# A change to a kernel

A Trainium2 kernel in raw Bass. Each change is traced through the code before it is run; then its result is given, and at the end why.

## The kernel

This version passes the check below. Parts that the changes do not touch are left out, as marked.

~~~python
from contextlib import ExitStack
import numpy as np
import concourse.bass as bass
from concourse import mybir
F32 = mybir.dt.float32
BF16 = mybir.dt.bfloat16
I32 = mybir.dt.int32
ALU = mybir.AluOpType
ACT = mybir.ActivationFunctionType
AX = mybir.AxisListType
B, S, D = 8, 256, 128
P = 128
T = B * S // P
C = 4
CT = T // C
CW = CT * P
BC = CW // S
NH = 4
HD = D // NH
R = B * NH
E = 8
FK = 4
GH = 2
NA = 16
AD = 8
NP = B * NA
CUT = 2 * P + P
QG = P // AD
OW = 32
HW = 64
OG = P // OW
SETS = -(-NP // 3)
SLOTS = NP // OG
RING = 3
AHEAD = 4
NEG = -1.0e30
LN_EPS = 1e-5
COLS = {}
C_CUT = T // 2
C_PARTS = (range(0, C_CUT), range(C_CUT, T))
C_TILES = [len(part) for part in C_PARTS]
C_PART_SLOTS = [n + E - 1 for n in C_TILES]
C_PART_GROUPS = [-(-n // CT) for n in C_PART_SLOTS]
C_SLOTS = sum(C_PART_SLOTS)
C_GROUPS = sum(C_PART_GROUPS)
# ... lines 46 to 52 stand in the diff
FIRST_SLOT = [sum(F_SLOTS[:p]) for p in range(len(PARTS) + 1)]
FIRST_GROUP = [sum(F_GROUPS[:p]) for p in range(len(PARTS) + 1)]
MAX_SLOTS = max(C_PART_SLOTS + F_SLOTS)
def _pack_columns():
    at = 0
    for name, width in (("bw", 1), ("bk", 1), ("bu", 1), ("bg", 1), ("bv", 1), ("bd", 1), ("b1", E * FK),
                        ("gq", 8), ("gk", 8), ("gv", 8), ("gbias", 1), ("thr", 1), ("rms", HD), ("bo", D),
                        ("waffT", E), ("gateT", E), ("b2", D), ("prio", E), ("one_row", 1), ("half", 2), ("head", NH)):
        COLS[name] = (at, width)
        at += width
    return at
NCOLS = _pack_columns()
CONST = {"ident": (0, P), "neg_ji": (P, P), "neg_ij": (2 * P, P), "before": (3 * P, 2 * S), "after": (3 * P + 2 * S, 2 * S),
         "earlier": (3 * P + 4 * S, P), "tile_sizes": (4 * P + 4 * S, T),
         "slot": (4 * P + 4 * S + T, MAX_SLOTS)}
NCONST = CONST["slot"][0] + MAX_SLOTS
def build(nc, x, ctx_in, ctxT_in, small_in, const_in, wp_in, wu_in, wo_in, w1_in, w2_in, lw_in, aw_in, sel_in, w12_in, w3_in, out):
    es = ExitStack()
    with es:
        def sb(name, shape, dt=F32):
            return es.enter_context(nc.sbuf_tensor(name, shape, dt))
        def sem(name):
            return es.enter_context(nc.semaphore(name))
        X = sb("X", [P, T, D])
        XN = sb("XN", [P, T, D])
        XNT = [sb(f"XNT{i}", [P, T * P]) for i in range(2)]
        small = sb("small", [P, NCOLS])
        const = sb("const", [P, NCONST])
        ctxT = sb("ctxT", [P, T * P])
        ones = sb("ones", [P, P])
        ident_b = sb("ident_b", [P, P], BF16)
        neg_ji_b = sb("neg_ji_b", [P, P], BF16)
        neg_ij_b = sb("neg_ij_b", [P, P], BF16)
        warm = sb("warm", [P, 512], BF16)
        wp = sb("wp", [P, 3 * D])
# ... lines 88 to 100 left out
        offset = sb("offset", [P, T])
        power = sb("power", [P, 2])
        scan_room = sb("scan_room", [P, 5, 2 * CW])
        gate, tnh, decay, drive, state = (scan_room[:, i, :].rearrange("p (n c) -> p n c", n=2) for i in range(5))
        zpad = sb("zpad", [P, 2, 68 * B])
# ... lines 106 to 186 left out
        f_rows = sb("f_rows", [P, TOP, T], I32)
# ... lines 188 to 208 left out
        f_back_rows = w_room[:, E * FK * P:].rearrange("p (j t d) -> p j t d", j=TOP, d=P)
# ... lines 210 to 224 left out
        v_d = nc.dram_tensor("v_rows", (B, 2, P, D), F32, kind="Internal").ap()
# ... lines 226 to 229 left out
        f_xg_d = [nc.dram_tensor(f"part_rows{h}", (F_SLOTS[h] * P, D), F32, kind="Internal").ap() for h in range(len(PARTS))]
        f_y_d = [nc.dram_tensor(f"part_outputs{h}", (F_SLOTS[h] * P, D), F32, kind="Internal").ap() for h in range(len(PARTS))]
        def problems(rows):
            return rows.rearrange("i p (g d) -> (i p g) d", d=AD).rearrange("(n p) d -> p n d", p=P)
# ... lines 234 to 252 left out
        s_out = sem("s_out")
# ... lines 254 to 324 left out
        token_back = [sem(f"token_back{c}") for c in range(C)]
# ... lines 326 to 330 left out
        d_turn = sem("d_turn")
        d_add = sem("d_add")
        e_fill = sem("e_fill")
        e_kv = sem("e_kv")
        e_kvc = sem("e_kvc")
        e_kvd = sem("e_kvd")
        e_va = sem("e_va")
        e_kt = sem("e_kt")
        e_ktc = sem("e_ktc")
        e_turn = sem("e_turn")
        e_turned = sem("e_turned")
        e_i = sem("e_i")
        e_max = sem("e_max")
        e_j = sem("e_j")
        e_p = sem("e_p")
        e_causal = sem("e_causal")
        e_rec = sem("e_rec")
        e_read = sem("e_read")
        e_o = sem("e_o")
        e_od = [sem(f"e_od{i}") for i in range(2)]
        e_ot = [sem(f"e_ot{i}") for i in range(2)]
        e_add = sem("e_add")
        s_w12 = sem("s_w12")
        s_w3 = sem("s_w3")
        f_zero = sem("f_zero")
        f_top = sem("f_top")
        f_d = sem("f_d")
        f_ex = sem("f_ex")
        f_sorted = sem("f_sorted")
        f_expert = sem("f_expert")
        f_sent = [sem(f"f_sent{h}") for h in range(len(PARTS))]
        f_w = sem("f_w")
        f_h = sem("f_h")
        f_silu = sem("f_silu")
        f_mul = sem("f_mul")
# ... lines 366 to 371 stand in the diff
        D_OUT = (ps[1], ps[5])
        KEYS_AHEAD = 3
        D_AT = {of: 3 * C + n for n, of in enumerate(((3, 0), (3, 1), (4, 0), (3, 2), (4, 1), (3, 3), (4, 2), (4, 3)))}
        D_TURN_BANK = {of: ps[3 if of in ((4, 2), (4, 3)) else 0] for of in D_AT}
        KEY_BLOCKS, QUERY_BLOCKS = 4 * C, 4 * C
        KEYS_OF = {"scan 0": range(0, 2), "scan 1": range(2, 4), "out 0": range(4, 6), "out 1": range(6, 11), "turn": range(11, 12),
                   "scan 3": range(12, 14), "last": range(14, 16)}
        KEY_AT = {k: k + 4 * (k >= 12) + 4 * (k >= 14) for k in range(KEY_BLOCKS)}
        QUERY_AT = {(c, q): 4 * c + q + (12, 14, 16, 16)[c] for c in range(C) for q in range(4)}
        G_BANK = 2
        KV_BANK = (4, 3, 6, 5)
        DECAY_BANK, SCORE_BANK = (2, 3, 0), (4, 5, 1)
        EARLY = 2
        ROUTE_BANK = ((6, 7), (6, 7), (4, 5), (4, 5))
        BASE_SLOT = C_SLOTS - 10
        def chunk_behind(b):
            c = (b - 3) // 2
            return c if b % 2 == 1 and 0 <= c < EARLY else None
        def set_at(step, offset):
            return step - offset if 0 <= step - offset < SETS else None
        def problems_of(u):
            return range(3 * u, min(3 * u + 3, NP))
        def last_set(m):
            return (OG * m + OG - 1) // 3
        def slot_at(step, offset):
            for m in range(SLOTS):
                if step == last_set(m) + offset:
                    return m
            return None
        def batch_at(step, offset):
            for b in range(B):
                if step == last_set(NA // OG * (b + 1) - 1) + offset[b == B - 1]:
                    return b
            return None
        AT_T, AT_J, AT_PV, AT_GROUP = 2, 5, 6, 7
        AT_OUT, AT_Y, AT_STATS, AT_NORM, AT_XT, AT_GATE = (9, 11), (9, 11), (9, 11), (10, 12), (10, 13), (11, 14)
        AT_TOP, AT_SECOND, AT_PLACE, AT_MOVE, AT_PICK, AT_SEND, AT_TABLE = (11, 14), (12, 15), (13, 16), (14, 17), (15, 18), (15, 18), (16, 19)
        SLOT_START = [SETS + AT_PV + SLOT_DELAY + FIRST_SLOT[h] + h for h in range(len(PARTS))]
        LAST = SLOT_START[-1] + F_SLOTS[-1] + 1
        def chunk_at(step, offset):
# ... lines 412 to 419 stand in the diff
            for h, start in enumerate(SLOT_START):
                if 0 <= step - behind - start < F_SLOTS[h]:
                    return h, step - behind - start
            return None
        def turn_at(step):
            for h, start in enumerate(SLOT_START):
                g, left = divmod(step - start + 3, CT)
                if step == start - 1:
                    return h, 0
                if left == 0 and 0 < g < F_GROUPS[h]:
                    return h, g
            return None
        def group_tiles(h, g):
            return g * CT, min((g + 1) * CT, F_SLOTS[h])
        def loads_of(h, g):
            return 1 + sum(g < n for n in F_GROUPS[:h]) + (g < C_GROUPS)
        def c_place(n):
            h = int(n >= C_PART_SLOTS[0])
            m = n - h * C_PART_SLOTS[0]
            return h * C_PART_GROUPS[0] + m // CT, m % CT
        def c_part(g):
            h = int(g >= C_PART_GROUPS[0])
            return h, g - h * C_PART_GROUPS[0]
        def c_slots(g):
            h, k = c_part(g)
            n0 = h * C_PART_SLOTS[0]
            return range(n0 + k * CT, n0 + min((k + 1) * CT, C_PART_SLOTS[h]))
        def c_rows_of(g):
            at = c_slots(g)[0] % (RING * 3 * CUT // D)
            return xg[:, at:at + len(c_slots(g)), :]
        def c_dram(room, g):
            h, k = c_part(g)
            return room[h][k * CT * P:(k * CT + len(c_slots(g))) * P].rearrange("(t p) d -> p t d", p=P)
        def part_and_group(n):
            h = max(h for h in range(len(PARTS)) if FIRST_GROUP[h] <= n)
# ... lines 455 to 462 left out
        for step in range(LAST):
            for kind, which in (("t", slot_at(step, AT_T)), ("pv", slot_at(step, AT_PV)), ("group", slot_at(step, AT_GROUP)),
                                ("out", batch_at(step, AT_OUT)), ("gate", chunk_at(step, AT_GATE)), ("route", part_at(step, AT_PLACE)),
                                ("slots", turn_at(step)), ("y", batch_at(step, AT_Y)), ("norm", chunk_at(step, AT_XT))):
                if which is not None:
                    fills.append((kind, which))
        fill_of = {f: n for n, f in enumerate(fills)}
        by_dve = ("t", "group", "y", "gate", "route")
        def fill_bank(f):
            return ps[6 + f % 2]
        def read_count(f):
            mine = fills[f][0] in by_dve
            return sum((kind in by_dve) == mine for kind, _ in fills[:f + 1])
        def wait_read(eng, f):
            eng.wait_ge(e_read if fills[f][0] in by_dve else e_turned, read_count(f))
        block = es.enter_context(nc.Block())
        @block.sync
        def _(sp):
            def load_x(k, tiles):
                sp.dma_start(X[:, tiles, :], x.rearrange("(t p) d -> p t d", p=P)[:, tiles, :]).then_inc(s_x[k], 16)
# ... lines 483 to 500 left out
            for h in range(len(PARTS)):
                sp.dma_start(f_xg_d[h].rearrange("(t p) d -> p t d", p=P), zero_row.unsqueeze(1).to_broadcast([P, F_SLOTS[h], P])).then_inc(f_zero, 16)
            sp.dma_start(lw[:], lw_in).then_inc(s_lw, 16)
            for b in range(B):
# ... lines 505 to 518 left out
            sp.wait_ge(e_kvd, 16 * B)
            for b in range(B):
                sp.dma_start(Va[:, b * 2 * NA:(b + 1) * 2 * NA, 0:AD], problems(v_d[b])).then_inc(e_va, 16)
            for g in range(C_GROUPS):
                sp.wait_ge(c_yc, g + 1)
                sp.dma_start(c_dram(y_d, g),
                             yg[:, g % C, 0:len(c_slots(g)) * P].rearrange("p (t d) -> p t d", d=D)).then_inc(slot_stored[g], 16)
            sp.wait_ge(d_add, C)
            sp.dma_start(w12, w12_in).then_inc(s_w12, 16)
            sp.wait_ge(e_kt, KEY_AT[KEY_BLOCKS - 1] + 1)
            sp.dma_start(w3, w3_in).then_inc(s_w3, 16)
            def load_slots(h):
                sp.wait_ge(f_sent[h], 16 * TOP * len(PARTS[h]))
                if h == 0:
                    sp.wait_ge(e_j, SETS // 2 + 1)
                else:
                    sp.wait_ge(e_j, SETS)
                    sp.wait_ge(e_turn, fill_of["slots", (h - 1, F_GROUPS[h - 1] - 1)] + 1)
                for g in range(F_GROUPS[h]):
                    t0, t1 = group_tiles(h, g)
                    sp.dma_start(slot_rows_of(h, g), f_xg_d[h][t0 * P:t1 * P].rearrange("(t p) d -> p t d", p=P)).then_inc(slot_load[g], 16)
            for b in range(B):
                if b == B - 1:
                    load_slots(0)
                sp.wait_ge(e_o, NA // OG * (b + 1))
                sp.dma_start(problems(o_d[2 * b:2 * b + 2]), Os[:, b % 2]).then_inc(e_od[b % 2], 16)
                sp.wait_ge(e_od[b % 2], 16 * (b // 2 + 1))
                if b >= 2:
                    sp.wait_ge(e_turn, fill_of["out", b - 2] + 1)
                sp.dma_start(Otm[:, b % 2], o_d[2 * b:2 * b + 2].rearrange("i p d -> p i d")).then_inc(e_ot[b % 2], 16)
            for n in range(FIRST_GROUP[-1]):
                if n + 2 in FIRST_GROUP[1:-1]:
                    load_slots(FIRST_GROUP.index(n + 2))
                h, g = part_and_group(n)
                t0, t1 = group_tiles(h, g)
                sp.wait_ge(f_yc, n + 1)
# ... lines 555 to 564 stand in the diff
            pool.memset(power[:, 0:1], -0.5)
            pool.memset(power[:, 1:2], 0.5).then_inc(pool_seq, 1)
            pool.memset(gz[:], 0.0).then_inc(c_gz, 1)
            pool.memset(zpad[:], 0.0)
            pool.memset(zero_row, 0.0)
            pool.memset(first_max_of[:], 0.0)
            pool.memset(warm[:], 1.0)
            pool.memset(v_room[:, T * NH * (HD + 1):T * NH * (HD + 1) + HW], 0.0)
            pool.memset(vaug[:, :, :, HD:HD + 1], 1.0).then_inc(pool_const, 1)
            ln_count = [0]
            def rstd_of(c):
                ln_count[0] += 1
                pool.wait_ge(var_ready, ln_count[0])
                t0, t1 = c * CT, (c + 1) * CT
                pool.tensor_tensor(rstd[:, t0:t1], vareps[:, t0:t1], power[:, 0:1].to_broadcast([P, CT]), ALU.pow).then_inc(rstd_ready, 1)
            pool.wait_ge(pool_seq, 1)
            pool.wait_ge(s_small, 16)
            pow_count = [0]
            def scale_and_offset(c):
                ln_count[0] += 1
                pow_count[0] += 1
                pool.wait_ge(var_ready, ln_count[0])
                t0, t1 = c * CT, (c + 1) * CT
                pool.tensor_tensor(rstd[:, t0:t1], vareps[:, t0:t1], power[:, 0:1].to_broadcast([P, CT]), ALU.pow).then_inc(a_pow, 1)
                pool.wait_ge(a_pow, pow_count[0])
                pool.tensor_tensor(offset[:, t0:t1], neg_mean[:, t0:t1], rstd[:, t0:t1], ALU.mult).then_inc(rstd_ready, 1)
            for c in range(C):
                scale_and_offset(c)
            for c in range(C):
                pool.wait_ge(xn_ready, c + 1)
                if c < 2:
                    pool.wait_ge(s_x[c], 16)
                ch = X[:, c * CT:(c + 1) * CT, :]
                pool.tensor_tensor(ch, ch, col("bo").unsqueeze(1).to_broadcast([P, CT, D]), ALU.add).then_inc(a_bias, 1)
            pool.tensor_tensor(gkv[:], col("gk"), col("gv"), ALU.add).then_inc(pool_seq, 1)
            pool.wait_ge(pool_seq, 2)
            for n, g in enumerate((col("gq"), gkv[:])):
                z = zpad[:, n, :].rearrange("p (b s) -> p b s", s=68)
                for k in range(2):
                    last = pool.tensor_copy(z[:, :, 32 * k:32 * k + 4],
                                            g[:, 4 * k:4 * k + 4].unsqueeze(1).to_broadcast([P, B, 4]))
# ... lines 606 to 626 left out
            for b in range(B):
                if b + KEYS_AHEAD < B:
                    spread_keys(b + KEYS_AHEAD)
                if b == B - 1:
# ... lines 631 to 638 left out
            for h, part in enumerate(C_PARTS):
                pool.wait_ge(c_rows, h + 1)
                for t in part:
                    pool.indirect_dma_start(out=xg_d[h], out_offset=bass.IndirectOffsetOnAxis(ap=to_row[:, t:t + 1], axis=0),
                                            in_=XN[:, t, :], in_offset=None).then_inc(c_sent[h], 16)
# ... lines 644 to 652 left out
            def fetch_tokens(c, which):
                for t in which:
                    t += c * CT
                    pool.indirect_dma_start(out=XN[:, t, :], out_offset=None, in_=y_d[int(t >= C_CUT)],
                                            in_offset=bass.IndirectOffsetOnAxis(ap=from_row[:, t:t + 1], axis=0)).then_inc(token_back[c], 16)
            pool.wait_ge(c_zrow, 16 * (1 + len(C_PARTS)))
            pool.wait_ge(c_split, len(C_PARTS))
            for h, part in enumerate(C_PARTS):
                pool.wait_ge(c_sent[h], 16 * C_TILES[h])
                for t in part:
                    pool.indirect_dma_start(out=XN[:, t, :], out_offset=None, in_=others_d,
                                            in_offset=bass.IndirectOffsetOnAxis(ap=e_row[:, t:t + 1], axis=0)).then_inc(token_back[t // CT], 16)
# ... lines 665 to 670 left out
                rstd_of(c)
            slots_are_stored(1)
            pool.wait_ge(c_badd, C)
            fetch_tokens(early, range(CT))
            fetch_tokens(early + 1, range(CT))
            rstd_of(0)
            scale_and_offset(2)
            rstd_of(1)
            scale_and_offset(3)
            rstd_of(2)
            rstd_of(3)
            for step in range(LAST):
                v = set_at(step, AT_J)
                if v is not None:
                    pool.wait_ge(e_p, v + 1)
                    for n in problems_of(v):
                        cells = pT[:, v % RING, n % 3, :].rearrange("p (a c) -> p a c", c=P)[:, 0::2, :]
                        last = pool.affine_select(cells, cells, [[0, 2], [1, P]], ALU.is_ge, 0.0, base=0, channel_multiplier=-1)
                    last.then_inc(e_causal, 1)
                c = chunk_at(step, AT_STATS)
                if c is not None:
                    rstd_of(c)
                for i in range(T):
                    h = part_at(step - i, AT_SEND)
                    if h is not None and i < len(PARTS[h]):
                        if i == 0:
                            pool.wait_ge(f_zero, 16 * len(PARTS))
                            pool.wait_ge(f_sorted, h + 1)
                        t = PARTS[h].start + i
                        for j in range(TOP):
                            pool.indirect_dma_start(out=f_xg_d[h], out_offset=bass.IndirectOffsetOnAxis(ap=f_rows[:, j, t:t + 1], axis=0),
                                                    in_=XN[:, t, :], in_offset=None).then_inc(f_sent[h], 16)
            for h, part in enumerate(PARTS):
                for g in range(F_GROUPS[h]):
                    pool.wait_ge(slot_stored[g], 16 * loads_of(h, g))
# ... lines 706 to 712 stand in the diff
            ln_count = [0]
            def copy_xnt(layer):
                def one(c):
                    n = ln_count[0]
                    act.wait_ge(xnt_turned, n + 1)
                    act.activation(XNT[layer % 2][:, c * CW:(c + 1) * CW], ps[n % 2][:], ACT.Copy).then_inc(xnt_ready, 1)
                    ln_count[0] += 1
                return one
            def apply_norm(c):
                ln_applied[0] += 1
                act.wait_ge(rstd_ready, ln_applied[0])
                for t in range(c * CT, (c + 1) * CT):
                    last = act.activation(XN[:, t, :], X[:, t, :], ACT.Identity, bias=offset[:, t:t + 1], scale=rstd[:, t:t + 1])
                last.then_inc(xn_ready, 1)
            def copy_front(layer, c):
                act.wait_ge(xnt_turned, layer * C + c + 1)
                act.activation(XNT[layer][:, c * CW:(c + 1) * CW], A_TURN[:], ACT.Copy).then_inc(xnt_ready, 1)
            def a_sigmoid(c):
                act.wait_ge(a_proj, 3 * c + 1)
                if c >= 2:
                    act.wait_ge(a_shrink, c - 1)
                act.activation(gate[:, c % 2, :], ps[A_BANK[c % 2][0]][:], ACT.Sigmoid, bias=col("bw")).then_inc(a_gate, 1)
            def a_tanh(c):
                act.wait_ge(a_proj, 3 * c + 2)
                act.activation(tnh[:, c % 2, :], ps[A_BANK[c % 2][1]][:], ACT.Tanh, bias=col("bk")).then_inc(a_gate, 1)
            def a_add_one(c):
                act.wait_ge(a_shrink, c + 1)
                act.activation(decay[:, c % 2, :], decay[:, c % 2, :], ACT.Identity, bias=1.0).then_inc(a_decay, 1)
            ln_applied = [0]
            act.wait_ge(s_small, 16)
            act.wait_ge(c_gz, 1)
            for e in range(E):
                last = act.activation(gz[:, e, :, e], small[:, COLS["b1"][0] + FK * e:COLS["b1"][0] + FK * e + FK], ACT.Gelu)
            last.then_inc(c_gb, 1)
            act.wait_ge(pool_seq, 1)
# ... lines 748 to 777 left out
            for b in range(B // 2):
# ... lines 779 to 781 left out
            for b in range(B // 2, B):
# ... lines 783 to 807 left out
            copy_values(B - 1)
# ... lines 809 to 848 left out
            def d_apply(c):
                act.wait_ge(rstd_ready, D_AT[3, c] + 1)
                act.wait_ge(c_acc, c + 1)
                for t in range(c * CT, (c + 1) * CT):
                    last = act.activation(XN[:, t, :], X[:, t, :], ACT.Identity, bias=offset[:, t:t + 1], scale=rstd[:, t:t + 1])
# ... lines 854 to 859 left out
            def d_gates(c):
                if c >= 2:
                    act.wait_ge(d_scan, c - 1)
                for k, (dst, func, bias) in enumerate(((gate, ACT.Sigmoid, "bg"), (tnh, ACT.Tanh, "bv"), (state, ACT.Sigmoid, "bd"))):
# ... lines 864 to 904 left out
            def share_powers(h):
                part = slice(PARTS[h].start, PARTS[h].stop)
                act.wait_ge(f_d, h + 1)
                act.activation(f_e[:, part], f_z[:, part], ACT.Exp).then_inc(f_ex, 1)
            def f_weights(h, m):
# ... lines 910 to 918 left out
                act.activation(w12_now[:, n % 2, :], w12[:, bass.ds(e, 1), :].rearrange("p a f -> p (a f)"), ACT.Copy).then_inc(f_w, 1)
            for step in range(LAST):
                v = set_at(step, AT_J)
                if v is not None:
                    act.wait_ge(e_j, v + 1)
                    if v >= RING:
                        act.wait_ge(e_turn, fill_of["pv", (3 * (v - RING) + 2) // OG] + 1)
# ... lines 926 to 928 left out
                if m is not None:
                    f = fill_of["pv", m]
                    act.wait_ge(e_turn, f + 1)
                    if m >= 2:
                        act.wait_ge(e_turn, fill_of["group", m - 2] + 1)
                    act.activation(OV[:, m % 2, :], fill_bank(f)[:, 0:S], ACT.Copy).then_inc(e_turned, 1)
                b = batch_at(step, AT_OUT)
                if b is not None:
                    f = fill_of["out", b]
                    if b >= 2:
                        act.wait_ge(e_turn, fill_of["y", b - 2] + 1)
# ... lines 940 to 942 left out
                if turn is not None:
                    f = fill_of["slots", turn]
# ... lines 945 to 955 left out
                if h is not None and h < len(PARTS) - 1:
                    share_powers(h)
                for h, start in enumerate(SLOT_START):
# ... lines 959 to 972 left out
                if c is not None:
                    f = fill_of["norm", c]
                    act.wait_ge(e_turn, f + 1)
                    act.activation(XNT[0][:, c * CW:(c + 1) * CW], fill_bank(f)[:], ACT.Copy).then_inc(e_turned, 1)
            share_powers(len(PARTS) - 1)
        @block.tensor
        def _(pe):
# ... lines 980 to 1027 left out
            def x_gates(c):
                pe.wait_ge(xnt_ready, C + c + 1)
                for b in range(BC * c, BC * (c + 1)):
                    last = pe.matmul(ps[G_BANK][0:2 * R, 0:S], zpad[:, 0, b * 64:b * 64 + 64], XNT[1][:, b * S:(b + 1) * S],
                                     start=False, stop=(b == B - 1))
# ... lines 1033 to 1073 left out
            for b in range(B // 2, B):
# ... lines 1075 to 1079 left out
            for n, src in enumerate((g_b, g_e)):
# ... lines 1081 to 1084 left out
            def b_scores(r):
# ... lines 1086 to 1090 left out
                if r == 0:
                    pe.wait_ge(b_turned, 1)
                    pe.wait_ge(c_wsum, 1)
                    pe.wait_ge(e_kvc, B)
# ... lines 1095 to 1134 left out
            b_values(B - 1)
            b_turn_values(B - 1)
# ... lines 1137 to 1190 left out
            def c_turn_group(g):
# ... lines 1192 to 1194 left out
                rows = c_rows_of(g)
                for i in range(len(c_slots(g))):
                    last = pe.transpose(ps[g % 2][:, i * P:(i + 1) * P], rows[:, i, :], ident)
# ... lines 1198 to 1210 left out
            def c_down(n):
# ... lines 1212 to 1217 left out
                for k in range(FK):
                    last = pe.matmul(o, hS[:, n % 2, k, :], w2[:, bass.ds(e, 1), k, :], start=(k == 0), stop=(k == FK - 1))
# ... lines 1220 to 1291 left out
            def first_pass(u):
# ... lines 1293 to 1299 left out
                for n in problems_of(u):
                    m, rows, q = place_of(n)
                    pe.matmul(ps[n % 3][:, P:CUT], q[rows, P:S], KT[rows, m, :], start=False, stop=True, skip_group_check=True)
                for n in problems_of(u):
                    m, rows, q = place_of(n)
                    last = pe.matmul(ps[n % 3][:, 0:P], q[rows, 0:P], KT[rows, m, 0:P], start=False, stop=True, skip_group_check=True)
# ... lines 1306 to 1345 left out
            pe.wait_ge(e_va, 16 * B)
            pe.wait_ge(e_fill, 1)
            def next_fill(kind, which):
                f = fill_of[kind, which]
# ... lines 1350 to 1352 left out
            for step in range(LAST):
# ... lines 1354 to 1360 left out
                if v is not None:
                    if v >= 1:
                        pe.wait_ge(e_p, v)
                    wait_read(pe, fill_of["t", problems_of(v)[-1] // OG])
                    for n in problems_of(v):
                        m, rows, q = place_of(n)
                        pe.matmul(ps[3 + n % 3][:, 0:S], KT[rows, m, 0:P], QM[rows, m % AHEAD, :], start=True, stop=True)
                    for n in problems_of(v):
                        m, rows, q = place_of(n)
                        last = pe.matmul(ps[3 + n % 3][:, S:CUT], KT[rows, m, P:S], QM[rows, m % AHEAD, P:S], start=True, stop=True)
# ... lines 1371 to 1383 left out
                if m is not None:
                    f = next_fill("group", m)
                    wait_read(pe, fill_of["pv", m])
# ... lines 1387 to 1389 left out
                b = batch_at(step, AT_OUT)
# ... lines 1391 to 1397 left out
                if c is not None:
                    f = next_fill("gate", c)
                    wait_read(pe, fill_of["norm", c])
# ... lines 1401 to 1405 left out
                if h is not None:
                    f = next_fill("route", h)
                    pe.wait_ge(f_top, h + 1)
                    width = len(PARTS[h]) * E
                    sent = disp[:, PARTS[h].start:PARTS[h].stop, :].rearrange("p t e -> p (t e)")
# ... lines 1411 to 1413 left out
                if turn is not None:
# ... lines 1415 to 1417 left out
                    rows = slot_rows_of(h, g)
                    t0, t1 = group_tiles(h, g)
                    for i in range(t1 - t0):
                        last = pe.transpose(fill_bank(f)[:, i * P:(i + 1) * P], rows[:, i, :], ident)
# ... lines 1422 to 1427 left out
                if slot is not None:
                    h, m = slot
                    n = FIRST_SLOT[h] + m
                    wait_read(pe, fill_of["slots", (h, m // CT)])
# ... lines 1432 to 1441 left out
                if slot is not None:
# ... lines 1443 to 1452 left out
                    for k in range(GH):
                        last = pe.matmul(ps[3 + group % 2][:, (m % CT) * P:(m % CT + 1) * P], f_hS[:, n % 2, GH + k, :], w3[:, bass.ds(e, 1), k, :],
                                         start=(k == 0), stop=(k == GH - 1))
                    last.then_inc(f_y, 1)
                b = batch_at(step, AT_Y)
                if b is not None:
                    f = next_fill("y", b)
                    wait_read(pe, fill_of["out", b])
# ... lines 1461 to 1471 left out
        def _(dve):
# ... lines 1473 to 1478 left out
            def tile_stats(t0, t1):
                for t in range(t0, t1):
                    last = dve.bn_stats(stats[:, t, :], X[:, t, :])
# ... lines 1482 to 1488 left out
            def tile_apply(c, i):
# ... lines 1490 to 1493 left out
                last = dve.tensor_scalar(XN[:, t, :], X[:, t, :], mv[:, t, 0:1], rstd[:, t:t + 1], ALU.subtract, ALU.mult)
# ... lines 1495 to 1506 left out
            def a_inputs(c):
# ... lines 1508 to 1511 left out
                dve.scalar_tensor_tensor(out=drive[:, k, :], in0=ps[A_BANK[k][2]][:], scalar=col("bu"), in1=gate[:, k, :],
                                         op0=ALU.add, op1=ALU.mult).then_inc(a_drive, 1)
                dve.wait_ge(a_gate, 2 * c + 2)
                dve.scalar_tensor_tensor(out=decay[:, k, :], in0=tnh[:, k, :], scalar=-1.0, in1=gate[:, k, :],
# ... lines 1516 to 1534 left out
            def a_residual(c):
                dve.wait_ge(a_out, c + 1)
                dve.wait_ge(a_bias, c + 1)
                ch = X[:, c * CT:(c + 1) * CT, :]
# ... lines 1539 to 1585 left out
            def b_divide(b):
# ... lines 1587 to 1596 left out
                link(dve.tensor_reduce(hv[:], hq[:], AX.X, ALU.add))
                dve.tensor_scalar(hv2[:], hv[:], 1.0 / HD, 1e-6, ALU.mult, ALU.add).then_inc(pow_asked, 1)
            def b_norm(b):
                dve.wait_ge(pow_done, b + 1 + int(b == B - 1))
                link(dve.tensor_tensor(hq[:], hh[:], hv[:].unsqueeze(2).to_broadcast([P, 2 * NH, HD]), ALU.mult))
                link(dve.tensor_tensor(hh[:], hq[:], rms1[:].unsqueeze(1).to_broadcast([P, 2 * NH, HD]), ALU.mult))
                xx = X[:, 2 * b:2 * b + 2, :].rearrange("p i (q w) -> p q i w", q=2)
                dve.tensor_tensor(xx, xx, hh[:].rearrange("p (q i f) d -> p q i (f d)", q=2, i=2), ALU.add).then_inc(b_num, 1)
            for r in range(R):
# ... lines 1606 to 1613 left out
                for c in range(EARLY):
# ... lines 1615 to 1621 left out
                    if 4 <= k < 4 + CT:
                        if c == 0 and k == 4:
                            dve.wait_ge(e_kvd, 16 * B)
# ... lines 1625 to 1627 left out
            b_norm(B - 2)
            dve.wait_ge(b_num, 2 * BC * (EARLY + 1))
            norm_stats(EARLY)
            b_divide(B - 1)
            def first_max(dst, scores, best, tiles=slice(0, T)):
                n = tiles.stop - tiles.start
                link(dve.tensor_tensor(eq[:, tiles], scores[:, tiles], best[:, tiles].unsqueeze(2).to_broadcast([P, n, E]), ALU.is_equal))
                link(dve.tensor_tensor(pri[:, tiles], eq[:, tiles], col("prio").unsqueeze(1).to_broadcast([P, n, E]), ALU.mult))
                link(dve.tensor_reduce(pm[:, tiles], pri[:, tiles], AX.X, ALU.max))
                return dve.tensor_tensor(dst[:, tiles], pri[:, tiles], pm[:, tiles].unsqueeze(2).to_broadcast([P, n, E]), ALU.is_equal)
            def slot_places(n, in_tile, in_all):
# ... lines 1639 to 1645 left out
                link(dve.tensor_reduce(size[:], total, AX.X, ALU.add))
                link(dve.tensor_tensor(over, size[:].unsqueeze(2).to_broadcast([P, E, n]),
                                       cst("tile_sizes")[:, 0:n].unsqueeze(1).to_broadcast([P, E, n]), ALU.is_gt))
                link(dve.tensor_reduce(tiles_of[:], over, AX.X, ALU.add))
# ... lines 1650 to 1654 left out
            def slot_experts(n, dst):
                link(dve.tensor_tensor(passed[:, 0:n], tile_end[:].unsqueeze(1).to_broadcast([P, n, E]),
                                       cst("slot")[:, 0:n].unsqueeze(2).to_broadcast([P, n, E]), ALU.is_le))
                link(dve.tensor_reduce(expert_f[:, 0:n], passed[:, 0:n], AX.X, ALU.add))
                link(dve.tensor_scalar(expert_f[:, 0:n], expert_f[:, 0:n], float(E - 1), None, ALU.min))
                return dve.tensor_copy(dst, expert_f[:, 0:n])
            def affinities(h):
                n = C_TILES[h]
                part = slice(C_PARTS[h].start, C_PARTS[h].stop)
                dve.wait_ge(pow_done, B + 2 * h)
# ... lines 1665 to 1670 left out
                link(dve.tensor_reduce(amax[:, part], aff[:, part], AX.X, ALU.max))
                first_max(oh, aff, amax, part).then_inc(c_oh, 1)
                dve.wait_ge(c_oh, h + 1)
            def places(h):
# ... lines 1675 to 1680 left out
                link(dve.tensor_reduce(row_of[:, part], place, AX.X, ALU.add))
# ... lines 1682 to 1697 left out
            b_norm(B - 1)
            dve.wait_ge(b_num, 2 * B)
# ... lines 1700 to 1714 left out
                dve.scalar_tensor_tensor(out=cj[:, 0, lo], in0=row[:, lo], scalar=own, in1=cst("before")[:, m:m + S][:, lo],
                                         op0=ALU.is_ge, op1=ALU.mult, accum_out=cnt[:, 0, t:t + 1])
                dve.scalar_tensor_tensor(out=cj[:, 1, hi], in0=row[:, hi], scalar=own, in1=cst("after")[:, m:m + S][:, hi],
                                         op0=ALU.is_gt, op1=ALU.mult, accum_out=cnt[:, 1, t:t + 1]).then_inc(c_cnt, 1)
# ... lines 1719 to 1728 left out
            def c_weights(n):
# ... lines 1730 to 1734 left out
                dve.tensor_copy(w1_now[:, n % 2, :], w1[:, bass.ds(e, 1), :].rearrange("p a f -> p (a f)"))
                b1 = col("b1").rearrange("p (e k) -> p e k", e=E)
                dve.tensor_copy(b1_now[:, n % 2, :], b1[:, bass.ds(e, 1), :].rearrange("p a k -> p (a k)")).then_inc(c_w, 1)
# ... lines 1738 to 1751 left out
            def base_residual(c):
                dve.wait_ge(token_back[c], 16 * CT)
                ch = X[:, c * CT:(c + 1) * CT, :]
                dve.tensor_tensor(ch, XN[:, c * CT:(c + 1) * CT, :], ch, ALU.add).then_inc(c_badd, 1)
            def c_residual(c):
                dve.wait_ge(token_back[c], 32 * CT)
                dve.wait_ge(c_badd, C)
                ch = X[:, c * CT:(c + 1) * CT, :]
# ... lines 1760 to 1773 left out
            for n in range(2, C_SLOTS + 2):
# ... lines 1775 to 1777 left out
                if 0 <= t < T:
                    count(t)
                    for h, part in enumerate(C_PARTS):
# ... lines 1781 to 1798 left out
            def d_scan_chunk(c):
# ... lines 1800 to 1804 left out
                link(dve.tensor_tensor(gate[:, k, :], gate[:, k, :], tnh[:, k, :], ALU.mult))
                for b in range(BC):
                    sl = slice(b * S, (b + 1) * S)
                    last = dve.tensor_tensor_scan(drive[:, k, sl], decay[:, k, sl], gate[:, k, sl], 0.0, ALU.mult, ALU.add)
                last.then_inc(d_scan, 1)
            def d_residual(c):
                dve.wait_ge(d_turn, c + 1)
                ch = X[:, c * CT:(c + 1) * CT, :]
# ... lines 1813 to 1828 left out
            def best_one(h):
                part = slice(PARTS[h].start, PARTS[h].stop)
                link(dve.tensor_reduce(amax[:, part], aff[:, part], AX.X, ALU.max))
                link(first_max(oh, aff, amax, part))
            def best_other(h):
                part = slice(PARTS[h].start, PARTS[h].stop)
                link(dve.scalar_tensor_tensor(out=rden[:, part], in0=oh[:, part], scalar=-3.0e38, in1=aff[:, part], op0=ALU.mult, op1=ALU.add))
                link(dve.tensor_reduce(f_m2[:, part], rden[:, part], AX.X, ALU.max))
# ... lines 1837 to 1839 left out
            def place_rooms(h):
                n = len(PARTS[h])
                total, running, over, place = (sums[:, k * E * T:k * E * T + E * n] for k in range(4))
                return tuple(a.rearrange("p (e t) -> p e t", e=E) for a in (total, running, over)) + (place.rearrange("p (t e) -> p t e", e=E),)
            def count_rows(h):
                n = len(PARTS[h])
                total, running, over, place = place_rooms(h)
                f = fill_of["route", h]
                dve.wait_ge(e_turn, f + 1)
                dve.tensor_copy(place, fill_bank(f)[:, 0:E * n].rearrange("p (t e) -> p t e", e=E))
                dve.tensor_copy(total, fill_bank(f)[:, E * n:2 * E * n].rearrange("p (t e) -> p e t", e=E)).then_inc(e_read, 1)
                dve.wait_ge(e_read, read_count(f))
# ... lines 1852 to 1854 left out
                link(dve.tensor_reduce(size[:], total, AX.X, ALU.add))
            def move_rows(h):
                n = len(PARTS[h])
# ... lines 1858 to 1861 left out
                link(dve.tensor_reduce(tiles_of[:], over, AX.X, ALU.add))
# ... lines 1863 to 1865 left out
            def pick_rows(h):
                part = slice(PARTS[h].start, PARTS[h].stop)
                n = len(PARTS[h])
                total, running, over, place = place_rooms(h)
                link(dve.tensor_tensor(place, place, shift[:].unsqueeze(1).to_broadcast([P, n, E]), ALU.add))
                for j, pick in enumerate((oh, ndisp)):
                    link(dve.tensor_tensor(eq[:, part], place, pick[:, part], ALU.mult))
                    link(dve.tensor_reduce(f_row[:, part], eq[:, part], AX.X, ALU.add))
                    last = dve.tensor_copy(f_rows[:, j, part], f_row[:, part])
# ... lines 1875 to 1877 left out
            def shares(h):
                part = slice(PARTS[h].start, PARTS[h].stop)
# ... lines 1880 to 1887 left out
            for step in range(LAST):
                u = set_at(step, 1)
                if u is not None:
                    n, best = best_of(u)
                    newest = problems_of(u)[-1] // OG
                    dve.wait_ge(e_i, u + 1)
                    if newest >= RING:
                        dve.wait_ge(e_turn, fill_of["t", newest - RING] + 1)
                    dve.tensor_reduce(best[:, :, AD], banks(0, n)[:, :, 0:P], AX.X, ALU.max)
                m = slot_at(step, AT_T)
                if m is not None:
                    f = fill_of["t", m]
                    dve.wait_ge(e_turn, f + 1)
                    if m >= AHEAD:
                        dve.wait_ge(e_j, last_set(m - AHEAD) + 1)
                    for i in range(2):
                        half = slice(i * P, (i + 1) * P)
                        last = dve.scalar_tensor_tensor(out=QM[:, m % AHEAD, half], in0=fill_bank(f)[:, 0:P], scalar=col("half")[:, i:i + 1],
                                                        in1=QT[m // 16][:, m % 16, half], op0=ALU.mult, op1=ALU.subtract)
                    last.then_inc(e_read, 1)
                if u is not None:
                    dve.tensor_reduce(best[:, :, AD + 1], banks(0, n)[:, :, P:CUT], AX.X, ALU.max).then_inc(e_max, 1)
                g = slot_at(step, AT_GROUP)
                if g is not None:
                    b, a = divmod(g * OG, NA)
                    f = fill_of["group", g]
                    dve.wait_ge(e_turn, f + 1)
                    if a == 0 and b >= 2:
                        dve.wait_ge(e_od[b % 2], 16 * (b // 2))
                    o = fill_bank(f)[:, 0:2 * P].rearrange("p (i a d) -> p i a d", i=2, d=OW)
                    dve.reciprocal(orec[:], o[:, :, :, AD]).then_inc(e_rec, 1)
                    dve.wait_ge(e_rec, g + 1)
                    dst = Os[:, b % 2, 2 * a:2 * (a + OG), :].rearrange("p (a i) d -> p i a d", i=2)
                    dve.tensor_tensor(dst, o[:, :, :, 0:AD], orec[:].unsqueeze(3).to_broadcast([P, 2, OG, AD]), ALU.mult).then_inc(e_read, 1)
                    dve.wait_ge(e_read, read_count(f))
                    dve.sem_inc(e_o, 1)
                c = chunk_at(step, AT_GATE)
                if c is not None:
                    f = fill_of["gate", c]
                    dve.wait_ge(e_turn, f + 1)
# ... lines 1928 to 1934 stand in the diff
                    best_other(h)
                h = part_at(step, AT_PLACE)
                if h is not None:
                    count_rows(h)
                h = part_at(step, AT_MOVE)
                if h is not None:
                    move_rows(h)
                h = part_at(step, AT_PICK)
                if h is not None:
                    pick_rows(h)
                h = part_at(step, AT_TABLE)
                if h is not None:
                    slot_experts(F_SLOTS[h], f_expert_of[:, FIRST_SLOT[h]:FIRST_SLOT[h + 1]]).then_inc(f_expert, 1)
                    if h < len(PARTS) - 1:
                        shares(h)
                slot = slots_at(step)
                if slot is not None:
                    h, m = slot
                    n = FIRST_SLOT[h] + m
                    dve.wait_ge(f_silu, n + 1)
                    if n >= 2:
                        dve.wait_ge(f_y, n - 1)
                    dve.tensor_tensor(f_hS[:, n % 2, GH:, :], ps[n % 2][:, GH * P:].rearrange("p (k c) -> p k c", k=GH),
                                      f_hS[:, n % 2, 0:GH, :], ALU.mult).then_inc(f_mul, 1)
                c = chunk_at(step, AT_NORM)
                if c is not None:
                    norm_apply(c)
                slot = slots_at(step, 1)
                if slot is not None and (slot[1] % CT == CT - 1 or slot[1] == F_SLOTS[slot[0]] - 1):
                    h, m = slot
                    group = FIRST_GROUP[h] + m // CT
                    w = (m % CT + 1) * P
                    dve.wait_ge(f_y, FIRST_SLOT[h] + m + 1)
                    if group >= 4:
                        h, g = part_and_group(group - 4)
                        dve.wait_ge(slot_stored[g], 16 * loads_of(h, g))
                    dve.tensor_copy(f_yg[:, group % 4, 0:w], ps[3 + group % 2][:, 0:w]).then_inc(f_yc, 1)
                b = batch_at(step, AT_Y)
                if b is not None:
                    f = fill_of["y", b]
                    dve.wait_ge(e_turn, f + 1)
                    xx = X[:, 2 * b:2 * b + 2, :]
                    dve.tensor_tensor(xx, fill_bank(f)[:, 0:2 * P].rearrange("p (t d) -> p t d", d=D), xx, ALU.add).then_inc(e_read, 1)
                    dve.wait_ge(e_read, read_count(f))
                    dve.sem_inc(e_add, 1)
                c = chunk_at(step, AT_STATS)
# ... lines 1981 to 1990 stand in the diff
                    dve.wait_ge((f_first, f_acc)[j], c + 1)
def _constants():
    c = np.zeros((P, NCONST), np.float32)
    i = np.arange(P)
    c[:, 0:P] = np.eye(P, dtype=np.float32)
    c[:, P:2 * P] = np.where(i[:, None] > i[None, :], NEG, 0.0)
    c[:, 2 * P:3 * P] = np.where(i[None, :] > i[:, None], NEG, 0.0)
    for name, values in (("earlier", i[:, None] < i[None, :]), ("tile_sizes", P * np.arange(T)[None, :]),
                         ("slot", np.arange(MAX_SLOTS)[None, :])):
        at, width = CONST[name]
        c[:, at:at + width] = values
    s = np.arange(S)
    for h in range(2):
        before = (s[None, :] < (h * P + i)[:, None]).astype(np.float32)
        c[:, 3 * P + h * S:3 * P + (h + 1) * S] = before
        c[:, 3 * P + 2 * S + h * S:3 * P + 2 * S + (h + 1) * S] = 1.0 - before
    return c
def kernel(**inputs):
    import concourse.bacc as _bacc
    from concourse import mybir as _mybir
    from concourse.bass_utils import run_bass_kernel_spmd as _run
    g = {k: np.asarray(v) for k, v in inputs.items()}
    small = np.zeros((P, NCOLS), np.float32)
    def put(name, a):
        at, w = COLS[name]
        small[0:a.shape[0], at:at + w] = a
    def by_head(w):
        padded = np.zeros((D, QG, OW), np.float32)
        padded[:, :, 0:AD] = w.reshape(D, QG, AD)
        return padded.reshape(D, QG * OW)
    bp = g["L0_attn_bp"].reshape(3, D)
    put("bw", bp[0][:, None])
    put("bk", bp[1][:, None])
    put("bu", g["L0_attn_bu"][:, None])
    put("bg", g["L1_attn_bg"][:, None])
# ... lines 2026 to 2029 left out
    for n, name in enumerate(("gq", "gk", "gv")):
        put(name, np.concatenate([gi[n], gf[n]], axis=1))
    put("gbias", np.concatenate([np.tile(g["L0_xattn_igate_bias"], B), np.tile(g["L0_xattn_fgate_bias"], B)])[:, None])
# ... lines 2033 to 2042 left out
    rows = np.arange(3 * R)[:, None, None] % R
    selector = np.where(rows == np.arange(R)[None, :, None], 0xBF80BF80, 0).astype(np.uint32)
    selector = np.ascontiguousarray(np.broadcast_to(selector, (3 * R, R, P // 2))).reshape(3 * R, R * P // 2)
    arrays = {
        "x": g["x"].reshape(B * S, D),
        "ctx": g["ctx_1024"].reshape(B * S, D),
        "ctxT": g["ctx_1024"].reshape(B * S, D).T,
# ... lines 2050 to 2056 left out
        "lw": np.concatenate([g["L1_attn_Wg"].T, g["L1_attn_Wv"].T, g["L1_attn_Wd"].T], axis=1),
        "aw": np.concatenate([by_head(g["L1_xattn_wq"].T), by_head(g["L1_xattn_wk"].T), g["L1_xattn_wv"].T, g["L1_xattn_wo"].T], axis=1),
# ... lines 2059 to 2068 left out
    args.append(nc.dram_tensor("out_x", (B * S, D), F32, kind="ExternalOutput").ap())
    build(nc, *args)
    r = _run(nc, [feed], core_ids=[0])
    return r.results[0]["out_x"].reshape(B, S, D)
~~~

## The check

Each version is built for the chip and then run in the instruction-level simulator with its race detector on. The run must end, and the outputs must be finite and agree with the reference within bounds. A version can fail by a data race, a semaphore race, a deadlock, NaN or inf, wrong values, a read of memory that it has not written, or a refusal by the build. The simulator fills memory that was never written with NaN and refuses most reads of bytes that still belong to an earlier tile.

## Change 1, to the kernel above

~~~diff
--- before.py
+++ after.py
@@ -46,7 +46,9 @@
 C_ZERO = [n * P for n in C_PART_SLOTS]
 RANK_DELAY = 3
 TOP = 2
-PARTS = (range(0, T - 2 * CT), range(T - 2 * CT, T))
+PARTS = (range(0, T - 2 * CT), range(T - 2 * CT, T - CT // 2), range(T - CT // 2, T))
+LAST_PART_BEHIND = 4
+TOKEN_GROUPS = (range(0, CT), range(CT, 2 * CT), range(2 * CT, 3 * CT), range(3 * CT, T - CT // 2), range(T - CT // 2, T))
 SLOT_DELAY = 1
 F_SLOTS = [TOP * len(part) + E - 1 for part in PARTS]
 F_GROUPS = [-(-n // CT) for n in F_SLOTS]
@@ -366,6 +368,7 @@
         f_y = sem("f_y")
         f_yc = sem("f_yc")
         f_first = sem("f_first")
+        last_back = sem("last_back")
         f_acc = sem("f_acc")
         A_BANK = ((2, 3, 4), (5, 6, 7))
         A_TURN, A_OUT = ps[0], ps[1]
@@ -412,8 +415,10 @@
             b = batch_at(step, offset)
             return b // BC if b is not None and b % BC == BC - 1 else None
         def part_at(step, offset):
-            for h, part in enumerate(PARTS):
-                if batch_at(step, offset) == part.stop * P // S - 1:
+            if batch_at(step, offset) == PARTS[0].stop * P // S - 1:
+                return 0
+            for h in range(1, len(PARTS)):
+                if batch_at(step - LAST_PART_BEHIND * (h - 1), offset) == B - 1:
                     return h
             return None
         def slots_at(step, behind=0):
@@ -555,10 +560,10 @@
                 sp.dma_start(f_y_d[h][t0 * P:t1 * P].rearrange("(t p) d -> p t d", p=P),
                              f_yg[:, n % 4, 0:(t1 - t0) * P].rearrange("p (t d) -> p t d", d=D)).then_inc(slot_stored[g], 16)
             rows = out.rearrange("(t p) d -> p t d", p=P)
-            for c in range(C):
+            for c, tiles in enumerate(TOKEN_GROUPS):
                 sp.wait_ge(f_acc, c + 1)
-                sp.dma_start(rows[:, c * CT:(c + 1) * CT, :], X[:, c * CT:(c + 1) * CT, :]).then_inc(s_out, 16)
-            sp.wait_ge(s_out, 16 * C)
+                sp.dma_start(rows[:, tiles.start:tiles.stop, :], X[:, tiles.start:tiles.stop, :]).then_inc(s_out, 16)
+            sp.wait_ge(s_out, 16 * len(TOKEN_GROUPS))
         @block.gpsimd
         def _(pool):
             pool.memset(ones[:], 1.0)
@@ -706,7 +711,8 @@
                 for t in part:
                     for j in range(TOP):
                         pool.indirect_dma_start(out=f_back_rows[:, j, t, :], out_offset=None, in_=f_y_d[h],
-                                                in_offset=bass.IndirectOffsetOnAxis(ap=f_rows[:, j, t:t + 1], axis=0)).then_inc(token_back[t // CT], 16)
+                                                in_offset=bass.IndirectOffsetOnAxis(ap=f_rows[:, j, t:t + 1], axis=0)).then_inc(
+                                                    last_back if h == len(PARTS) - 1 else token_back[t // CT], 16)
         @block.scalar
         def _(act):
             act.dma_start(small[:], small_in).then_inc(s_small, 16)
@@ -1928,7 +1934,7 @@
                     dve.tensor_copy(aff[:, c * CT:(c + 1) * CT], fill_bank(f)[:, 0:CT * E].rearrange("p (t e) -> p t e", e=E)).then_inc(e_read, 1)
                 h = part_at(step, AT_TOP)
                 if h is not None:
-                    dve.wait_ge(e_read, read_count(fill_of["gate", PARTS[h].stop // CT - 1]))
+                    dve.wait_ge(e_read, read_count(fill_of["gate", (PARTS[h].stop - 1) // CT]))
                     best_one(h)
                 h = part_at(step, AT_SECOND)
                 if h is not None:
@@ -1981,10 +1987,13 @@
                 if c is not None:
                     norm_stats(c)
             shares(len(PARTS) - 1)
-            for c in range(C):
-                dve.wait_ge(token_back[c], 32 * CT + 16 * TOP * CT)
+            for c, tiles in enumerate(TOKEN_GROUPS):
+                if tiles == PARTS[-1]:
+                    dve.wait_ge(last_back, 16 * TOP * len(tiles))
+                else:
+                    dve.wait_ge(token_back[tiles[0] // CT], 32 * CT + 16 * TOP * len(tiles))
                 for j, weight in enumerate((f_m2, f_p2)):
-                    for t in range(c * CT, (c + 1) * CT):
+                    for t in tiles:
                         last = dve.scalar_tensor_tensor(out=X[:, t, :], in0=f_back_rows[:, j, t, :], scalar=weight[:, t:t + 1],
                                                         in1=X[:, t, :], op0=ALU.mult, op1=ALU.add)
                     last.then_inc((f_first, f_acc)[j], 1)
~~~

### Trace

1. Hunks in order.
 - PARTS becomes (0..8), (8..14), (14..16). LAST_PART_BEHIND=4 and five TOKEN_GROUPS are added. Everything sized by PARTS changes.
 - New semaphore `last_back`.
 - `part_at`: part 0 keyed to its batch, parts 1 and 2 to batch B-1, with part 2 four steps later.
 - SP output: five stores from X, waits on f_acc 1..5, `s_out` total 80.
 - Pool gathers: the last part increments `last_back`.
 - DVE top: the gate index becomes `(stop - 1) // CT`.
 - DVE tail: five groups, per-group waits, X tiles by group.

2. Constants. T=16, CT=4, E=8. F_SLOTS = 23, 19, 11; F_GROUPS = 6, 5, 3; FIRST_SLOT = 0, 23, 42, 53; FIRST_GROUP = 0, 6, 11, 14. MAX_SLOTS stays 23, so `const` keeps its layout. SLOT_START = 50, 50+23+1=74, 50+42+2=94; LAST = 94+11+1 = 106. The last use of `slots_at(step, 1)` is step 94+10+1 = 105, inside the loop.

3. `part_at` by hand. `last_set(31)` = 127//3 = 42 and `last_set(15)` = 21. Part 0, whose batch is 8*128//256-1 = 3, gets TOP 32, SECOND 33, PLACE 34, MOVE 35, PICK 36, TABLE 37. Part 1 gets 56, 57, 58, 59, 60, 61. Part 2 gets 60, 61, 62, 63, 64, 65. No step holds two parts for one offset, so the single return value loses nothing.

4. Do parts 1 and 2 collide in shared scratch (`sums`, `size`, `tiles_of`, `shift`, `tile_end`)? Part 1 uses these from PLACE at 58 to `slot_experts` at 61, and `count_rows(2)` first writes them at 62. At 60 and 61 part 2 runs `best_one` and `best_other`, whose printed operands `amax`, `oh`, `eq`, `pri`, `pm`, `rden`, `f_m2` are sliced to tiles 14..15. `pick_rows(1)` writes `eq[:, part]` for 8..13. All of this is on DVE with links. The distance of four is exactly enough.

5. The gate wait. For h=1, (14-1)//4 = 3; for h=2, 15//4 = 3; for h=0, 7//4 = 1. Gate 3 is copied at 42+14 = 56, earlier in the same DVE step than TOP of part 1. Chunk 1 is at 32, likewise ahead of TOP of part 0. The old expression would have given 14//4-1 = 2 for part 1, so the new one is needed and right.

6. Fills. Route 2 enters at step 62. `fills` is built by the same `part_at`, and PE reaches gate, route and slots in the list's order. DVE reads t, group, gate, route, y in list order too, so `read_count` matches. PE waits `f_top` 3, due from DVE's step 61 (the increment is in left-out lines); DVE needs route 2 only at 62. No cycle appears.

7. `turn_at`. Part 0: 49, 51, 55, 59, 63, 67. Part 1: 73, 75, 79, 83, 87. Part 2: 93, 95, 99. Could an earlier part's formula claim a later step? At 75, part 0 gives g=7, not below 6. At 95, part 1 gives g=6, not below 5. At 99 it gives 7. Each group g is turned at start+4g-3, before its first slot at start+4g.

8. Sends. At step 64, i=0 gives part 2 tile 14 and i=4 gives part 1 tile 12. Pool therefore waits `f_sorted` 3 before part 1's last two tiles are sent. Does DVE need those sends before step 64? Its slot work up to then is part 0's, loaded from `f_xg_d[0]`; part 1 turns start at 73. No cycle. `f_zero` reaches 16*3 from three DMAs, and `f_sent[1]` must reach 16*2*6 = 192 and `f_sent[2]` 64, which are the numbers sent.

9. SP order. FIRST_GROUP[1:-1] = [6, 11], so `load_slots(1)` comes at n=4 and `load_slots(2)` at n=9. The latter waits for turn (1,4), at step 87. Stores 0..8 are already issued. DVE's copy of group 8 falls at step 74+11+1 = 86 and waits store 4; group 9 falls at 90 and waits store 5. Nothing before step 87 needs store 9, so SP advances, and part 2's rows are requested before turn 93. The wait on the last turned group also means PE has read all of part 1's rows before part 2's are loaded, whichever room the left-out `slot_rows_of` names.

10. Shared DMA semaphores. `loads_of(2, 0)` = 1+2+1 = 4 (C_GROUPS = 8), and `loads_of(1, 4)` = 3. Can two stores on one `slot_stored[g]` be in flight? Store 11 (part 2, g=0) follows f_yc 12; DVE had waited for store 6 (part 1, g=0) at group 10. Store 12 follows the wait for 7 at group 11, and 13 the wait for 8 at group 12. Part 1's g=4, store 10, follows the wait for store 4 at group 8. So the DMA warning of the Trainium skill, that partial increments of two DMAs on one semaphore can meet a wait early, is not met.

11. ACT and shares. `shares(1)` now runs inside the loop at 61 and needs `f_ex` from `share_powers(1)`, which now also runs inside ACT's loop since 1 < 2. Its exact step is in left-out lines; it waits `f_d` 2, and its operands `f_e[:, part]`, `f_z[:, part]` are disjoint from part 2's. The same pairing carries h=0. `share_powers(2)` and `shares(2)` are the two tails. No printed line closes a cycle.

12. Final gathers. Base `token_back[c]` is 32*CT = 128. Groups 0..2 add 16*2*4 = 128, giving 256. Tiles 12 and 13 add 64: the wait is 128 + 16*2*2 = 192, exactly all increments of `token_back[3]`. Tiles 14 and 15 give `last_back` 4*16 = 64, awaited as 16*2*2 = 64. `tiles == PARTS[-1]` compares equal ranges and is true only for the fifth group. Every wait is a full count, as the Trainium skill requires for a DMA.

13. Read and write of X at the tail. For group c the j=0 pass increments `f_first`, DVE waits c+1, then j=1 increments `f_acc`. SP stores the same tiles after `f_acc` c+1, while DVE writes other tiles. The five groups cover 0..15 once. `f_m2` and `f_p2` for parts 0 and 1 come from the loop, for part 2 from `shares(2)` ahead of the tail.

14. Space and operands. `f_xg_d` and `f_y_d` follow F_SLOTS. `f_expert_of` is written to column 53; its declaration is left out. Two semaphores are added (`last_back`, one `f_sent`); the total cannot be formed. Affected APs are shorter slices of kinds already used by the same engines.

15. Weighing. The riskiest new access is part 2's reuse of the single routing scratch, closed by TABLE of part 1 at 61 before `count_rows(2)` at 62. Next is part 2's load, put behind PE's turns of part 1's rows by the `e_turn` wait in `load_slots`. No fault found in printed lines; what remains is unseen sizes and ACT's step for `share_powers`. The forecast is that the version passes.

Verdict before the run: it passes the check (chance of passing: 84 in 100).

### Result

The version passed the check. It also gave the right result on a Trainium2 chip.

## Why change 1 passed

A near version failed with a semaphore race:

~~~text
SemaphoreRace: DVE (I-11770) waits for semaphore $203 token_back3 >= 192, which can be met by Pool (I-914) (incremented it to 144), Pool (I-917) (incremented it to 160), Pool (I-920) (incremented it to 176), Pool (I-923) (incremented it to 192) and also by Pool (I-929) (incremented it to 208), Pool (I-932) (incremented it to 224), Pool (I-935) (incremented it to 240), Pool (I-938) (incremented it to 256): on hardware the wait may pass after either.
~~~

From that version to this one:

~~~diff
--- before.py
+++ after.py
@@ -369,4 +369,5 @@
         f_yc = sem("f_yc")
         f_first = sem("f_first")
+        last_back = sem("last_back")
         f_acc = sem("f_acc")
         A_BANK = ((2, 3, 4), (5, 6, 7))
@@ -711,5 +712,6 @@
                     for j in range(TOP):
                         pool.indirect_dma_start(out=f_back_rows[:, j, t, :], out_offset=None, in_=f_y_d[h],
-                                                in_offset=bass.IndirectOffsetOnAxis(ap=f_rows[:, j, t:t + 1], axis=0)).then_inc(token_back[t // CT], 16)
+                                                in_offset=bass.IndirectOffsetOnAxis(ap=f_rows[:, j, t:t + 1], axis=0)).then_inc(
+                                                    last_back if h == len(PARTS) - 1 else token_back[t // CT], 16)
         @block.scalar
         def _(act):
@@ -1987,5 +1989,8 @@
             shares(len(PARTS) - 1)
             for c, tiles in enumerate(TOKEN_GROUPS):
-                dve.wait_ge(token_back[tiles[0] // CT], 32 * CT + 16 * TOP * (tiles[-1] % CT + 1))
+                if tiles == PARTS[-1]:
+                    dve.wait_ge(last_back, 16 * TOP * len(tiles))
+                else:
+                    dve.wait_ge(token_back[tiles[0] // CT], 32 * CT + 16 * TOP * len(tiles))
                 for j, weight in enumerate((f_m2, f_p2)):
                     for t in tiles:
~~~

The easiest place to break is the final gather of chunk 3, which `TOKEN_GROUPS` cuts into tiles 12–13 and 14–15. Before these gathers `token_back[3]` holds `32 * CT` = 128. Tiles 12 and 13 add 16·2·2 = 64.

In the near version tiles 14 and 15 raise the same semaphore. DVE waits for 192, while Pool's eight gathers carry it to 256. The message lists I-914 to I-923 for 144–192 and I-929 to I-938 for 208–256. DMA completions are unordered, so increments of the second four can fill the count before `f_back_rows` for tiles 12–13 has landed.

The line `last_back if h == len(PARTS) - 1 else token_back[t // CT]` takes the second four away. Then 192 is every increment `token_back[3]` ever gets, and `last_back` reaches 64, which is the wait `16 * TOP * len(tiles)`. In the original kernel each wait was `32 * CT + 16 * TOP * CT` = 256, also the full total.

The deciding rule is in the message and in the Trainium skill's DMA engine page: with several DMAs in flight on one semaphore and not ordered among themselves, a count that does not need all of them does not prove that a given one landed.

The scratch is kept apart too: `slot_experts` of part 1 runs at step 61, `count_rows` of part 2 at 62.

The trace in hindsight. The forecast was right. Step 12 decided it: 192 and 64 are the full totals of `token_back[3]` and `last_back`.

Step 1, "Everything sized by PARTS changes": `MAX_SLOTS` stays 23. Step 7, "Each group g is turned at start+4g-3": group 0 is turned at start-1, that is 49, 73 and 93; the formula holds for g of 1 and above. Step 4, "The distance of four is exactly enough": four is enough, but the printed lines do not show that three would fail, because the last printed use of `sums` by part 1 is `pick_rows` at step 60, and the printed lines of `count_rows` do not write the `tile_end` that `slot_experts` reads.

Step 6 rested on left-out lines for the `f_top` increment, step 9 for `slot_rows_of`, step 11 for the step of `share_powers`, step 14 for the size of `f_expert_of` and the semaphore total. The pass shows that no build refusal, hang or reported race came from these in the simulated run.

To carry over. When a change splits a group of DMAs that shared one completion semaphore into groups waited for separately, add up all increments that can be in flight on it: an earlier wait needs a semaphore that the later group does not raise, unless the later group's increments are ordered after that wait or after the increments that it counts.
